# A change to a kernel

A Trainium2 kernel in raw Bass. Each change is traced through the code before it is run; then its result is given, and at the end why.

## The inputs

From the reference program:

~~~python
kernel_name = 'mk_gnn_resnorm_d1_gnn_r8_6d634c'
_drawn_inputs = setup_inputs
def setup_inputs(seed: int=0):
    np.random.seed(seed)
    _w = jnp.asarray
    def _rec_inputs():
        import jax
        import jax.numpy as jnp
        _gk = jax.random.key(seed)
        x = -0.000202 + 1 * jax.random.normal(jax.random.fold_in(_gk, 1), (12500, 64), jnp.float32)
        src = jax.random.randint(jax.random.fold_in(_gk, 2), (400000,), 0, 12500, jnp.int32)
        dst = jnp.minimum((12500 * jax.random.uniform(jax.random.fold_in(_gk, 3), (400000,)) ** 2.0).astype(jnp.int32), 99999)
        _o = jnp.argsort(dst, stable=True)
        src = src[_o]
        dst = dst[_o]
        edge_attr_64 = -8.47137e-05 + 0.99988 * jax.random.normal(jax.random.fold_in(_gk, 11), (400000, 64), jnp.float32)
        return (x, src, dst, edge_attr_64)
    x, src, dst, edge_attr_64 = _rec_inputs()
    def _L0_gnn_setup():
        import jax, jax.numpy as jnp
        import numpy as np
        D = 64
        N_ATOMS = 12500
        N_BONDS = 187500
        def _gated_mlp(x, W1, b1, W2, b2, G1, g1, G2, g2):
            h = jax.nn.silu(x @ W1 + b1)
            h = jax.nn.silu(h @ W2 + b2)
            g = jax.nn.silu(x @ G1 + g1)
            g = jax.nn.sigmoid(g @ G2 + g2)
            return h * g
        key = jax.random.key(seed)
        ks = jax.random.split(key, 8)
        s = 1.0 / np.sqrt(D)
        return {'atom_features': jax.random.normal(ks[0], (N_ATOMS, D), jnp.float32), 'bond_features': jax.random.normal(ks[1], (N_BONDS, D), jnp.float32), 'W1': jax.random.normal(ks[2], (D, D), jnp.float32) * s, 'b1': jnp.zeros((D,), jnp.float32), 'W2': jax.random.normal(ks[3], (D, D), jnp.float32) * s, 'b2': jnp.zeros((D,), jnp.float32), 'G1': jax.random.normal(ks[4], (D, D), jnp.float32) * s, 'g1': jnp.zeros((D,), jnp.float32), 'G2': jax.random.normal(ks[5], (D, D), jnp.float32) * s, 'g2': jnp.zeros((D,), jnp.float32), 'bond_atom_indices': jax.random.randint(ks[6], (N_BONDS, 2), 0, N_ATOMS, jnp.int32)}
    _L0_gnn_all = _L0_gnn_setup()
    _L0_gnn_in = {k: v for k, v in _L0_gnn_all.items() if k in ('W1', 'b1', 'W2', 'b2', 'G1', 'g1', 'G2', 'g2')}
    del _L0_gnn_all
    return {'x': x, 'src': src, 'dst': dst, 'edge_attr_64': edge_attr_64, 'L0_gnn_W1': _L0_gnn_in['W1'], 'L0_gnn_b1': _L0_gnn_in['b1'], 'L0_gnn_W2': _L0_gnn_in['W2'], 'L0_gnn_b2': _L0_gnn_in['b2'], 'L0_gnn_G1': _L0_gnn_in['G1'], 'L0_gnn_g1': _L0_gnn_in['g1'], 'L0_gnn_G2': _L0_gnn_in['G2'], 'L0_gnn_g2': _L0_gnn_in['g2']}
def setup_inputs(seed=0):
    import zlib
    import numpy as np
    out = dict(_drawn_inputs(seed))
    spreads = {'L0_gnn_b1': (0.0, 0.1),
     'L0_gnn_b2': (0.0, 0.1),
     'L0_gnn_g1': (0.0, 0.327),
     'L0_gnn_g2': (0.0, 0.1)}
    factors = {}
    for name, (base, spread) in spreads.items():
        noise = np.random.default_rng([zlib.crc32(name.encode()), seed]).standard_normal(out[name].shape)
        drawn = base * np.exp(spread * noise) if base else spread * noise
        out[name] = jnp.asarray(drawn.astype(out[name].dtype))
    for name, factor in factors.items():
        out[name] = (out[name] * factor).astype(out[name].dtype)
    return out
~~~

## The kernel

This version passes the check below. Lines that stand in the diff are not repeated here, as marked.

~~~python
import numpy as np
import concourse.bass as bass
from concourse import mybir
from contextlib import ExitStack
P = 128
D = 64
NODES = 12500
EDGES = 400000
TILE = 128
TILES = 4
HALF = TILE * TILES
CHUNK = 2 * HALF
BODY = 4
CHUNKS = -(-EDGES // (CHUNK * BODY)) * BODY
HALVES = 2 * CHUNKS
HALF_ROWS = 112
HALF_COLS = HALVES // HALF_ROWS
WINDOW = 48
# ... lines 19 to 33 stand in the diff
        def ps(name, shape):
# ... lines 35 to 41 stand in the diff
        bias_rest = sb("bias_rest", [1, 2, P])
        bias_part = sb("bias_part", [1, 3, P], bf16)
        bias_rows = sb("bias_rows", [P, TILES, P], bf16)
# ... lines 45 to 51 stand in the diff
        msg = [sb(f"msg{s}", [P, 2 * TILES, 2, D]) for s in range(2)]
# ... lines 53 to 63 stand in the diff
        sq = [sb(f"sq{s}", [P, FINAL, D]) for s in range(2)]
        stat = sb("stat", [P, 4, BLOCKS])
# ... lines 66 to 114 stand in the diff
                  .then_inc(stored, 16)
            sp.wait_ge(stored, 16 * FINALS)
        @block.gpsimd
        def _(pool):
            pool.memset(ones[:, :], 1.0).then_inc(consts, 1)
            pool.iota(iota[:, :], [[1, WINDOW]], base=0, channel_multiplier=0,
                      allow_small_or_imprecise_dtypes=True).then_inc(consts, 1)
            pool.memset(fold[:, :], 0.0).then_inc(consts, 1)
            pool.wait_ge(consts, 3)
            for h in range(2):
# ... lines 125 to 137 stand in the diff
                pool.wait_ge(rest_ready, c + 1)
                pool.tensor_tensor(msg_low[s % 2][:, :, 0, :], rest, upper(rest), ALU.subtract)\
# ... lines 140 to 146 stand in the diff
                    pool.wait_ge(var_ready, f - 1)
                pool.tensor_tensor(sq[f % 2][:, :, :], y[f % 2][:, :, :], y[f % 2][:, :, :], ALU.mult)\
                    .then_inc(squared, 1)
        @block.scalar
# ... lines 151 to 200 stand in the diff
            whole = bias_in[:, :]
            for k in range(3):
                dve.tensor_copy(bias_part[:, k, :], whole).then_inc(bias_step, 1)
                dve.wait_ge(bias_step, 2 * k + 2)
                if k < 2:
                    dve.tensor_tensor(bias_rest[:, k, :], whole, bias_part[:, k, :], ALU.subtract)\
# ... lines 207 to 256 stand in the diff
                    .broadcast_to([P, FINAL, D])
            def centre(f):
                cols = slice(f * FINAL, (f + 1) * FINAL)
                yf = y[f % 2]
                dve.wait_ge(fold_done, f + 1)
                if f >= 2:
                    dve.wait_ge(squared, f - 1)
                    dve.wait_ge(normed, f - 1)
                dve.scalar_tensor_tensor(yf[:, :, :], x_n[:, cols, :], 2.0,
                                         p_seg[f % 2][:, 0:FINAL * D].rearrange("p (b d) -> p b d", d=D),
                                         ALU.mult, ALU.add).then_inc(y_ready, 1)
                dve.wait_ge(y_ready, f + 1)
                dve.tensor_reduce(stat[:, 0, cols], yf[:, :, :], AX.X, ALU.add).then_inc(mean_ready, 1)
                dve.wait_ge(mean_ready, 2 * f + 1)
                dve.tensor_scalar(stat[:, 3, cols], stat[:, 0, cols], 1.0 / D, None, ALU.mult).then_inc(mean_ready, 1)
                dve.wait_ge(mean_ready, 2 * f + 2)
                dve.tensor_tensor(yf[:, :, :], yf[:, :, :], spread(3, f), ALU.subtract).then_inc(centred, 1)
            def norm(f):
# ... lines 275 to 309 stand in the diff
                for t in range(2 * TILES):
                    h, i = divmod(t, TILES)
# ... lines 312 to 352 stand in the diff
                for b in range(FINAL):
                    n = f * FINAL + b
                    last = pe.matmul(p_seg[f % 2][:, b * D:(b + 1) * D], sums[:, n * P:(n + 1) * P], fold[:, :],
                                     start=True, stop=True, skip_group_check=True)
                last.then_inc(fold_done, 1)
def kernel(x, src, dst, edge_attr_64, L0_gnn_W1, L0_gnn_b1, L0_gnn_W2, L0_gnn_b2,
           L0_gnn_G1, L0_gnn_g1, L0_gnn_G2, L0_gnn_g2):
    import concourse.bacc as bacc
    from concourse.bass_utils import run_bass_kernel_spmd
    f32 = np.float32
    e = np.zeros((CHUNKS * CHUNK, D), f32)
    e[:EDGES] = np.asarray(edge_attr_64)
    d = np.full((CHUNKS * CHUNK,), NODES, np.int32)
    d[:EDGES] = np.asarray(dst)
    n = np.zeros((NODES_PAD, D), f32)
    n[:NODES] = np.asarray(x)
    w1g1 = np.concatenate([np.asarray(L0_gnn_W1), np.asarray(L0_gnn_G1)], 1)
    arrays = {
        "x_nodes": n.reshape(BLOCKS, P, D).transpose(1, 0, 2),
        "x_edges": e.reshape(CHUNKS, 2, HALF, D).transpose(1, 3, 0, 2).reshape(P, CHUNKS, HALF),
        "dst_halves": d.reshape(HALF_ROWS, HALF_COLS, HALF),
        "dst_tiles": d.reshape(HALVES, TILES, TILE).transpose(2, 0, 1),
        "w_first": w1g1,
        "w_second": np.concatenate([np.asarray(L0_gnn_W2), np.asarray(L0_gnn_G2)], 0),
        "b_first": np.concatenate([np.asarray(L0_gnn_b1), np.asarray(L0_gnn_g1)]).reshape(P, 1),
        "b_second": np.concatenate([np.asarray(L0_gnn_b2), np.asarray(L0_gnn_g2)]).reshape(1, P),
    }
    arrays = {k: np.ascontiguousarray(v) for k, v in arrays.items()}
    nc = bacc.Bacc("TRN2", target_bir_lowering=False, num_devices=1)
    args = [nc.dram_tensor(k, v.shape, mybir.dt.from_np(v.dtype), kind="ExternalInput").ap()
            for k, v in arrays.items()]
    out = nc.dram_tensor("out", (P, BLOCKS, D), mybir.dt.float32, kind="ExternalOutput").ap()
    build(nc, *args, out)
    r = run_bass_kernel_spmd(nc, [arrays], core_ids=[0])
    return np.ascontiguousarray(r.results[0]["out"].transpose(1, 0, 2).reshape(NODES_PAD, D)[:NODES])
~~~

## The check

Each version is built for the chip and then run in the instruction-level simulator with its race detector on. The run must end, and the outputs must be finite and agree with the reference within bounds. A version can fail by a data race, a semaphore race, a deadlock, NaN or inf, wrong values, a read of memory that it has not written, or a refusal by the build. The simulator fills memory that was never written with NaN and refuses most reads of bytes that still belong to an earlier tile.

## Change 1, to the kernel above

~~~diff
--- before.py
+++ after.py
@@ -19,15 +19,30 @@
 BLOCKS = -(-NODES // P)
 NODES_PAD = BLOCKS * P
 SUM_COLS = -(-NODES_PAD // WINDOW) * WINDOW
+LEAD = 3
+SLOTS = 4
 WINDOWS = SUM_COLS // WINDOW
 LAST_BASE = SUM_COLS - WINDOW
 FINAL = 7
 FINALS = BLOCKS // FINAL
 EPS = 1e-5
 assert HALF_ROWS * HALF_COLS == HALVES and FINALS * FINAL == BLOCKS and CHUNKS % BODY == 0
-def build(nc, x_nodes, x_edges, dst_halves, dst_tiles, w_first, w_second, b_first, b_second, out):
-    fp32, bf16, i32 = mybir.dt.float32, mybir.dt.bfloat16, mybir.dt.int32
+def build(nc, x_nodes, x_edges, dst_halves, dst_tiles, first_weights, second_weights, b_first, b_second, out):
+    fp32, fp32r, bf16, i32 = mybir.dt.float32, mybir.dt.float32r, mybir.dt.bfloat16, mybir.dt.int32
     ALU, ACT, AX = mybir.AluOpType, mybir.ActivationFunctionType, mybir.AxisListType
+    def exists(c):
+        return not isinstance(c, int) or 0 <= c < CHUNKS
+    def wait(eng, sem, value):
+        if not isinstance(value, int) or value > 0:
+            eng.wait_ge(sem, value)
+    def pipeline(eng, step):
+        for s in range(-LEAD, BODY):
+            step(0, s)
+        with eng.Fori(1, CHUNKS // BODY - 1) as j:
+            for s in range(BODY):
+                step(j, s)
+        for s in range(BODY + LEAD):
+            step(CHUNKS // BODY - 1, s)
     with ExitStack() as ctx:
         def sb(name, shape, dt=fp32):
             return ctx.enter_context(nc.sbuf_tensor(name, shape, dt))
@@ -35,7 +50,9 @@
             return ctx.enter_context(nc.psum_tensor(name, shape, fp32))
         def sem(name):
             return ctx.enter_context(nc.semaphore(name))
-        w1g1 = sb("w1g1", [P, 2, P])
+        w1g1 = sb("w1g1", [P, P])
+        w1g1_high = sb("w1g1_high", [P, P], fp32r)
+        w1g1_low = sb("w1g1_low", [P, P], fp32r)
         w2g2 = sb("w2g2", [P, P])
         b1g1 = sb("b1g1", [P, 1])
         bias_in = sb("bias_in", [1, P])
@@ -45,7 +62,8 @@
         ones = sb("ones", [P, P], bf16)
         iota = sb("iota", [P, WINDOW])
         fold = sb("fold", [P, D])
-        x_in = [sb(f"x_in{s}", [P, HALF]) for s in range(BODY)]
+        x_in = [sb(f"x_in{s}", [P, HALF]) for s in range(SLOTS)]
+        x_parts = [sb(f"x_parts{s}", [P, 2, HALF], fp32r) for s in range(2)]
         hidden = [sb(f"hidden{s}", [P, 2, HALF]) for s in range(2)]
         silu = [sb(f"silu{s}", [P, 2 * TILES, D]) for s in range(2)]
         gate = [sb(f"gate{s}", [P, 2 * TILES, D]) for s in range(2)]
@@ -53,11 +71,15 @@
         msg_low = [sb(f"msg_low{s}", [P, 2 * TILES, 2, D], bf16) for s in range(2)]
         onehot = [sb(f"onehot{s}", [P, 2 * TILES, WINDOW], bf16) for s in range(2)]
         dst_h = sb("dst_h", [HALF_ROWS, HALF_COLS, HALF], i32)
-        least = sb("least", [HALF_ROWS, HALF_COLS])
-        base_h = sb("base_h", [HALF_ROWS, HALF_COLS], i32)
-        dst_t = sb("dst_t", [P, CHUNKS * 2, TILES], i32)
+        ends = sb("ends", [HALF_ROWS, 3, HALF_COLS])
+        base_span = sb("base_span", [HALF_ROWS, 2, HALF_COLS], i32)
+        dst_t = sb("dst_t", [P, HALVES, TILES], i32)
         base = sb("base", [P, HALVES], i32)
-        rel = sb("rel", [P, CHUNKS * 2, TILES])
+        span = sb("span", [1, HALVES], i32)
+        chunk_span = sb("chunk_span", [1, CHUNKS], i32)
+        most_span = sb("most_span", [1, 1], i32)
+        rel = sb("rel", [P, HALVES, TILES])
+        target = sb("target", [P, 2, TILES])
         sums = sb("sums", [P, SUM_COLS])
         x_n = sb("x_n", [P, BLOCKS, D])
         y = [sb(f"y{s}", [P, FINAL, D]) for s in range(2)]
@@ -66,49 +88,63 @@
         p_first = [ps(f"p_first{s}", [P, 2, HALF]) for s in range(2)]
         p_second = ps("p_second", [P, 2 * TILES, 2, D])
         p_seg = [ps(f"p_seg{s}", [P, 512]) for s in range(2)]
-        base_dram = nc.dram_tensor("base_scratch", (HALF_ROWS, HALF_COLS), i32, kind="Internal").ap()
-        weights_in = sem("weights_in")
-        x_loaded = [sem(f"x_loaded{s}") for s in range(BODY)]
-        bias_in_sem = sem("bias_loaded")
+        scratch = nc.dram_tensor("base_span_scratch", (2, HALF_ROWS, HALF_COLS), i32, kind="Internal").ap()
+        weights_in, bias_in_sem = sem("weights_in"), sem("bias_loaded")
+        x_loaded = [sem(f"x_loaded{s}") for s in range(SLOTS)]
         dst_h_in, dst_t_in = sem("dst_h_in"), sem("dst_t_in")
-        base_out, base_in = sem("base_out"), sem("base_in")
+        base_out, base_in, span_in = sem("base_out"), sem("base_in"), sem("span_in")
         x_n_in = sem("x_n_in")
-        consts = sem("consts")
-        bias_step, bias_moved, bias_ready = sem("bias_step"), sem("bias_moved"), sem("bias_ready")
-        weights_zero = sem("weights_zero")
-        msg_low_zero = sem("msg_low_zero")
+        consts, weights_zero, weights_split = sem("consts"), sem("weights_zero"), sem("weights_split")
+        bias_step, bias_moved = sem("bias_step"), sem("bias_moved")
+        msg_low_zero, sums_zero = sem("msg_low_zero"), sem("sums_zero")
+        ends_step, base_ready, rel_ready, spans_ready = sem("ends_step"), sem("base_ready"), sem("rel_ready"), sem("spans_ready")
+        high_ready, parts_ready = sem("high_ready"), sem("parts_ready")
+        first_done, hidden_ready = sem("first_done"), sem("hidden_ready")
+        second_done, silu_ready, gate_ready = sem("second_done"), sem("silu_ready"), sem("gate_ready")
+        onehot_ready, msg_ready = sem("onehot_ready"), sem("msg_ready")
         rest_ready, low_ready = sem("rest_ready"), sem("low_ready")
-        least_step = sem("least_step")
-        base_ready = sem("base_ready")
-        rel_ready = sem("rel_ready")
-        sums_zero = sem("sums_zero")
-        first_done, hidden_ready = sem("first_done"), sem("hidden_ready")
-        second_done = sem("second_done")
-        silu_ready, gate_ready = sem("silu_ready"), sem("gate_ready")
-        onehot_ready, msg_ready = sem("onehot_ready"), sem("msg_ready")
         seg_done, sums_added = sem("seg_done"), sem("sums_added")
-        fold_done = sem("fold_done")
-        y_ready, mean_ready, centred = sem("y_ready"), sem("mean_ready"), sem("centred")
-        squared, var_ready, std_ready = sem("squared"), sem("var_ready"), sem("std_ready")
-        var_ready_step = sem("var_sum_ready")
+        w_x, w_high, w_parts, w_first = sem("sweep_x"), sem("sweep_high"), sem("sweep_parts"), sem("sweep_first")
+        w_hidden, w_second, w_silu, w_gate = sem("sweep_hidden"), sem("sweep_second"), sem("sweep_silu"), sem("sweep_gate")
+        w_msg, w_rest, w_low = sem("sweep_msg"), sem("sweep_rest"), sem("sweep_low")
+        w_target, w_onehot, w_seg, w_added = sem("sweep_target"), sem("sweep_onehot"), sem("sweep_seg"), sem("sweep_added")
+        swept = sem("swept")
+        fold_done, y_ready, mean_ready, centred = sem("fold_done"), sem("y_ready"), sem("mean_ready"), sem("centred")
+        squared, var_sum, var_ready, std_ready = sem("squared"), sem("var_sum"), sem("var_ready"), sem("std_ready")
         rstd_ready, normed = sem("rstd_ready"), sem("normed")
         stored = sem("stored")
+        def sweep(eng, chunk_work, sems):
+            eng.wait_ge(spans_ready, 3)
+            most = eng.value_load(most_span[0:1, 0:1])
+            with eng.If(most > WINDOW - 1):
+                with eng.Fori(0, CHUNKS) as c:
+                    wide = eng.value_load(chunk_span[0:1, bass.ds(c, 1)])
+                    with eng.If(wide > WINDOW - 1):
+                        chunk_work(c)
+                    with eng.Else():
+                        for sem, by in sems:
+                            eng.sem_inc(sem, by)
         block = ctx.enter_context(nc.Block())
         @block.sync
         def _(sp):
-            sp.dma_start(x_in[0][:, :], x_edges[:, 0, :]).then_inc(x_loaded[0], 16)
-            for c in range(1, BODY):
-                sp.dma_start(x_in[c][:, :], x_edges[:, c, :]).then_inc(x_loaded[c], 16)
+            for s in range(SLOTS):
+                sp.dma_start(x_in[s][:, :], x_edges[:, s, :]).then_inc(x_loaded[s], 16)
             sp.wait_ge(bias_step, 6)
             for k in range(3):
-                for i in range(TILES):
-                    sp.dma_start(bias_rows[k:k + 1, i, :], bias_part[0:1, k, :]).then_inc(bias_moved, 16)
-            with sp.Fori(1, CHUNKS // BODY) as j:
-                for s in range(BODY):
-                    sp.wait_ge(first_done, j * BODY + (s + 1 - BODY))
-                    sp.dma_start(x_in[s][:, :], x_edges[:, bass.ds(j * BODY + s, 1), :].rearrange("p a n -> p (a n)"))\
+                sp.dma_start(bias_rows[k:k + 1, :, :],
+                             bias_part[0:1, k:k + 1, :].broadcast_to([1, TILES, P])).then_inc(bias_moved, 16)
+            sp.dma_start(x_n[:, :, :], x_nodes).then_inc(x_n_in, 16)
+            with sp.Fori(1, CHUNKS // SLOTS) as j:
+                for s in range(SLOTS):
+                    sp.wait_ge(parts_ready, (j * SLOTS + (s + 1 - SLOTS)) * 2)
+                    sp.dma_start(x_in[s][:, :], x_edges[:, bass.ds(j * SLOTS + s, 1), :].rearrange("p a n -> p (a n)"))\
                       .then_inc(x_loaded[s], 16)
-            sp.dma_start(x_n[:, :, :], x_nodes).then_inc(x_n_in, 16)
+            def chunk_work(c):
+                sp.wait_ge(w_added, c * WINDOWS + 1)
+                sp.dma_start(x_in[0][:, :], x_edges[:, bass.ds(c, 1), :].rearrange("p a n -> p (a n)"))\
+                  .then_inc(w_x, 16)
+            sp.wait_ge(sums_added, HALVES)
+            sweep(sp, chunk_work, [(w_x, 16)])
             for f in range(FINALS):
                 sp.wait_ge(normed, f + 1)
                 sp.dma_start(out[:, f * FINAL:(f + 1) * FINAL, :], x_n[:, f * FINAL:(f + 1) * FINAL, :])\
@@ -125,13 +161,13 @@
                 pool.affine_select(out=fold[:, :], in_=fold[:, :], compare_op=ALU.not_equal, fill=0.5,
                                    base=-D * h, pattern=[[-1, D]], channel_multiplier=1).then_inc(consts, 1)
                 pool.wait_ge(consts, 4 + h)
-            pool.memset(sums[:, :], 0.0).then_inc(sums_zero, 1)
             for s in range(2):
                 pool.memset(msg_low[s][:, :, :, :], 0.0).then_inc(msg_low_zero, 1)
+            pool.memset(sums[:, :], 0.0).then_inc(sums_zero, 1)
             pool.wait_ge(msg_low_zero, 2)
             def upper(ap):
                 return ap.bitcast(bf16).rearrange("p t (d two) -> p t d two", two=2)[:, :, :, 1]
-            def split(c, s):
+            def split(c, s, msg_ready, rest_ready, low_ready):
                 pool.wait_ge(msg_ready, c + 1)
                 whole, rest = msg[s % 2][:, :, 0, :], msg[s % 2][:, :, 1, :]
                 pool.tensor_tensor(rest, whole, upper(whole), ALU.subtract).then_inc(rest_ready, 1)
@@ -140,7 +176,8 @@
                     .then_inc(low_ready, 1)
             with pool.Fori(0, CHUNKS // BODY) as j:
                 for s in range(BODY):
-                    split(j * BODY + s, s)
+                    split(j * BODY + s, s, msg_ready, rest_ready, low_ready)
+            sweep(pool, lambda c: split(c, 0, w_msg, w_rest, w_low), [(w_rest, 1), (w_low, 1)])
             for f in range(FINALS):
                 pool.wait_ge(centred, f + 1)
                 if f >= 2:
@@ -151,50 +188,61 @@
         def _(act):
             act.dma_start(b1g1[:, :], b_first).then_inc(weights_in, 16)
             act.dma_start(bias_in[:, :], b_second).then_inc(bias_in_sem, 16)
-            act.wait_ge(weights_zero, 2)
+            for h in range(2):
+                act.dma_start(w1g1[h * D:(h + 1) * D, :], first_weights).then_inc(weights_in, 16)
+            act.dma_start(dst_h[:, :, :], dst_halves).then_inc(dst_h_in, 16)
+            act.wait_ge(weights_zero, 1)
             for h in range(2):
                 rows = slice(D * h, D * h + D)
-                act.dma_start(w1g1[rows, h, :], w_first).then_inc(weights_in, 16)
-                act.dma_start(w2g2[rows, rows], w_second[rows, :]).then_inc(weights_in, 16)
-            act.dma_start(dst_h[:, :, :], dst_halves).then_inc(dst_h_in, 16)
+                act.dma_start(w2g2[rows, rows], second_weights[rows, :]).then_inc(weights_in, 16)
             act.dma_start(dst_t[:, :, :], dst_tiles).then_inc(dst_t_in, 16)
-            act.wait_ge(base_ready, 1)
-            act.dma_start(base_dram, base_h[:, :]).then_inc(base_out, 16)
+            act.wait_ge(base_ready, 2)
+            act.dma_start(scratch.rearrange("k r h -> r k h"), base_span[:, :, :]).then_inc(base_out, 16)
             act.wait_ge(base_out, 16)
-            act.dma_start(base[:, :], base_dram.rearrange("a b -> (a b)").partition_broadcast(P))\
+            act.dma_start(base[:, :], scratch[0].rearrange("r h -> (r h)").partition_broadcast(P))\
                .then_inc(base_in, 16)
+            act.dma_start(span[:, :], scratch[1:2].rearrange("k r h -> k (r h)")).then_inc(span_in, 16)
             act.wait_ge(weights_in, 80)
-            def first(c, s, wait_free=True):
-                act.wait_ge(first_done, c + 1)
-                if wait_free:
-                    act.wait_ge(second_done, c - 1)
+            def high(s, high_ready):
+                for h in range(2):
+                    rows = slice(D * h, D * h + D)
+                    act.activation(x_parts[s % 2][rows, h, :], x_in[s % SLOTS][rows, :], ACT.Copy)\
+                       .then_inc(high_ready, 1)
+            def first(s, hidden_ready):
                 act.activation(hidden[s % 2][:, :, :], p_first[s % 2][:, :, :], ACT.Silu, bias=b1g1[:, 0:1])\
                    .then_inc(hidden_ready, 1)
-            def second(c, s, wait_free=True):
-                act.wait_ge(second_done, c + 1)
-                if wait_free:
-                    act.wait_ge(msg_ready, c - 1)
+            def second(s, silu_ready, gate_ready):
                 act.activation(silu[s % 2][:, :, :], p_second[:, :, 0, :], ACT.Silu).then_inc(silu_ready, 1)
                 act.activation(gate[s % 2][:, :, :], p_second[:, :, 1, :], ACT.Tanh, scale=0.5).then_inc(gate_ready, 1)
-            first(0, 0, False)
-            for c in range(BODY):
-                first(c + 1, c + 1, c >= 1)
-                second(c, c, c >= 2)
-            with act.Fori(1, CHUNKS // BODY - 1) as j:
-                for s in range(BODY):
-                    first(j * BODY + (s + 1), s + 1)
-                    second(j * BODY + s, s)
-            for c in range(CHUNKS - BODY, CHUNKS):
-                if c + 1 < CHUNKS:
-                    first(c + 1, c + 1)
-                second(c, c)
+            def step(j, s):
+                c = j * BODY + s
+                if exists(c + 1):
+                    wait(act, first_done, c + 2)
+                    wait(act, second_done, c)
+                    first(s + 1, hidden_ready)
+                if exists(c + 3):
+                    act.wait_ge(x_loaded[(s + 3) % SLOTS], j * 16 + 16 * ((s + 3) // SLOTS + 1))
+                    wait(act, first_done, c + 2)
+                    high(s + 3, high_ready)
+                if exists(c):
+                    act.wait_ge(second_done, c + 1)
+                    wait(act, msg_ready, c - 1)
+                    second(s, silu_ready, gate_ready)
+            pipeline(act, step)
+            def chunk_work(c):
+                act.wait_ge(w_x, c * 16 + 16)
+                high(0, w_high)
+                act.wait_ge(w_first, c + 1)
+                first(0, w_hidden)
+                act.wait_ge(w_second, c + 1)
+                second(0, w_silu, w_gate)
+            sweep(act, chunk_work, [(w_high, 2), (w_hidden, 1), (w_silu, 1), (w_gate, 1)])
             for f in range(FINALS):
                 act.wait_ge(var_ready, f + 1)
                 act.activation(stat[:, 2, f * FINAL:(f + 1) * FINAL], stat[:, 1, f * FINAL:(f + 1) * FINAL], ACT.Sqrt)\
                    .then_inc(std_ready, 1)
         @block.vector
         def _(dve):
-            dve.memset(w1g1[:, :, :], 0.0).then_inc(weights_zero, 1)
             dve.memset(w2g2[:, :], 0.0).then_inc(weights_zero, 1)
             dve.memset(bias_rows[:, :, :], 0.0).then_inc(bias_step, 1)
             dve.wait_ge(bias_in_sem, 16)
@@ -207,50 +255,102 @@
                        .then_inc(bias_step, 1)
                     dve.wait_ge(bias_step, 2 * k + 3)
                     whole = bias_rest[:, k, :]
-            dve.wait_ge(dst_h_in, 16)
-            dve.tensor_reduce(least[:, :], dst_h[:, :, :], AX.X, ALU.min).then_inc(least_step, 1)
-            dve.wait_ge(least_step, 1)
-            dve.tensor_scalar(base_h[:, :], least[:, :], 0.0, float(LAST_BASE), ALU.max, ALU.min)\
-               .then_inc(base_ready, 1)
-            dve.wait_ge(dst_t_in, 16)
-            dve.wait_ge(base_in, 16)
-            dve.tensor_tensor(rel[:, :, :], dst_t[:, :, :],
-                              base[:, :].rearrange("p (h o) -> p h o", o=1).broadcast_to([P, HALVES, TILES]),
-                              ALU.subtract).then_inc(rel_ready, 1)
-            dve.wait_ge(rel_ready, 1)
-            dve.wait_ge(consts, 5)
-            dve.wait_ge(sums_zero, 1)
-            def message(c, s, wait_free=True):
-                if wait_free:
-                    dve.wait_ge(seg_done, c - 1)
+            dve.wait_ge(weights_in, 80)
+            dve.tensor_copy(w1g1_high[:, :], w1g1[:, :]).then_inc(weights_split, 1)
+            dve.wait_ge(weights_split, 1)
+            dve.tensor_tensor(w1g1_low[:, :], w1g1[:, :], w1g1_high[:, :].bitcast(fp32), ALU.subtract)\
+               .then_inc(weights_split, 1)
+            def low(s, parts_ready):
+                for h in range(2):
+                    rows, other = slice(D * h, D * h + D), slice(D - D * h, 2 * D - D * h)
+                    dve.tensor_tensor(x_parts[s % 2][other, h, :], x_in[s % SLOTS][rows, :],
+                                      x_parts[s % 2][rows, h, :].bitcast(fp32), ALU.subtract)\
+                       .then_inc(parts_ready, 1)
+            def hot(s, relative, onehot_ready):
                 dve.tensor_tensor(onehot[s % 2][:, :, :],
                                   iota[:, :].rearrange("p (o w) -> p o w", o=1).broadcast_to([P, 2 * TILES, WINDOW]),
-                                  rel[:, bass.ds(c * 2, 2), :].rearrange("p h (i o) -> p (h i) o", o=1)
+                                  relative.rearrange("p h (i o) -> p (h i) o", o=1)
                                   .broadcast_to([P, 2 * TILES, WINDOW]),
                                   ALU.is_equal).then_inc(onehot_ready, 1)
-                dve.wait_ge(silu_ready, c + 1)
-                dve.wait_ge(gate_ready, c + 1)
+            def message(s, msg_ready):
                 dve.scalar_tensor_tensor(msg[s % 2][:, :, 0, :], gate[s % 2][:, :, :], 1.0, silu[s % 2][:, :, :],
                                          ALU.add, ALU.mult).then_inc(msg_ready, 1)
-            def add(c, s, wait_last=True):
-                starts = [dve.value_load(base[0:1, bass.ds(c * 2 + h, 1)], min_val=0, max_val=LAST_BASE)
-                          for h in range(2)]
-                dve.wait_ge(seg_done, c + 1)
-                for h in range(2):
-                    if h or wait_last:
-                        dve.wait_ge(sums_added, c * 2 + h)
-                    dve.tensor_tensor(sums[:, bass.ds(starts[h], WINDOW)], sums[:, bass.ds(starts[h], WINDOW)],
-                                      p_seg[s % 2][:, h * WINDOW:(h + 1) * WINDOW], ALU.add)\
-                       .then_inc(sums_added, 1)
-            message(0, 0, False)
-            for c in range(1, BODY):
-                message(c, c, c >= 2)
-                add(c - 1, c - 1, c >= 2)
-            with dve.Fori(1, CHUNKS // BODY) as j:
-                for s in range(BODY):
-                    message(j * BODY + s, s)
-                    add(j * BODY + (s - 1), s - 1)
-            add(CHUNKS - 1, CHUNKS - 1)
+            def step(j, s):
+                c = j * BODY + s
+                if exists(c + 3):
+                    dve.wait_ge(high_ready, (c + 4) * 2)
+                    wait(dve, first_done, c + 2)
+                    low(s + 3, parts_ready)
+                if s == 0 and isinstance(j, int) and j == 0:
+                    windows()
+                if exists(c):
+                    wait(dve, seg_done, c - 1)
+                    hot(s, rel[:, bass.ds(c * 2, 2), :], onehot_ready)
+                if exists(c - 2):
+                    starts = [dve.value_load(base[0:1, bass.ds(c * 2 + (h - 4), 1)], min_val=0, max_val=LAST_BASE)
+                              for h in range(2)]
+                    dve.wait_ge(seg_done, c - 1)
+                    for h in range(2):
+                        wait(dve, sums_added, c * 2 + (h - 4))
+                        dve.tensor_tensor(sums[:, bass.ds(starts[h], WINDOW)], sums[:, bass.ds(starts[h], WINDOW)],
+                                          p_seg[s % 2][:, h * WINDOW:(h + 1) * WINDOW], ALU.add)\
+                           .then_inc(sums_added, 1)
+                if exists(c):
+                    dve.wait_ge(silu_ready, c + 1)
+                    dve.wait_ge(gate_ready, c + 1)
+                    message(s, msg_ready)
+            def windows():
+                dve.wait_ge(dst_h_in, 16)
+                dve.tensor_reduce(ends[:, 0, :], dst_h[:, :, :], AX.X, ALU.min).then_inc(ends_step, 1)
+                dve.tensor_reduce(ends[:, 1, :], dst_h[:, :, :], AX.X, ALU.max).then_inc(ends_step, 1)
+                dve.wait_ge(ends_step, 2)
+                dve.tensor_scalar(ends[:, 2, :], ends[:, 0, :], 0.0, float(LAST_BASE), ALU.max, ALU.min)\
+                   .then_inc(ends_step, 1)
+                dve.wait_ge(ends_step, 3)
+                dve.tensor_copy(base_span[:, 0, :], ends[:, 2, :]).then_inc(base_ready, 1)
+                dve.tensor_tensor(base_span[:, 1, :], ends[:, 1, :], ends[:, 2, :], ALU.subtract)\
+                   .then_inc(base_ready, 1)
+                dve.wait_ge(dst_t_in, 16)
+                dve.wait_ge(base_in, 16)
+                dve.tensor_tensor(rel[:, :, :], dst_t[:, :, :],
+                                  base[:, :].rearrange("p (h o) -> p h o", o=1).broadcast_to([P, HALVES, TILES]),
+                                  ALU.subtract).then_inc(rel_ready, 1)
+                dve.wait_ge(span_in, 16)
+                dve.tensor_reduce(chunk_span[:, :], span[:, :].rearrange("p (c h) -> p c h", h=2), AX.X, ALU.max)\
+                   .then_inc(spans_ready, 1)
+                dve.wait_ge(spans_ready, 1)
+                dve.tensor_reduce(most_span[:, :], chunk_span[:, :], AX.X, ALU.max).then_inc(spans_ready, 2)
+                dve.wait_ge(rel_ready, 1)
+                dve.wait_ge(consts, 5)
+                dve.wait_ge(sums_zero, 1)
+            pipeline(dve, step)
+            def chunk_work(c):
+                dve.wait_ge(w_high, c * 2 + 2)
+                low(0, w_parts)
+                halves = bass.ds(c * 2, 2)
+                dve.tensor_scalar(target[:, :, :], rel[:, halves, :], float(WINDOW), float(1 << 20),
+                                  ALU.is_lt, ALU.mult).then_inc(w_target, 1)
+                dve.wait_ge(w_target, c * (2 + WINDOWS) + 1)
+                dve.tensor_tensor(target[:, :, :], target[:, :, :], dst_t[:, halves, :], ALU.add).then_inc(w_target, 1)
+                dve.wait_ge(w_silu, c + 1)
+                dve.wait_ge(w_gate, c + 1)
+                message(0, w_msg)
+                with dve.Fori(0, WINDOWS) as w:
+                    n = c * WINDOWS + w
+                    dve.wait_ge(w_target, c * (2 + WINDOWS) + w + 2)
+                    hot(0, target[:, :, :], w_onehot)
+                    dve.wait_ge(w_onehot, n + 1)
+                    dve.tensor_scalar(target[:, :, :], target[:, :, :], float(WINDOW), None, ALU.subtract)\
+                       .then_inc(w_target, 1)
+                    dve.wait_ge(w_seg, n + 1)
+                    window = bass.ds(w * WINDOW, WINDOW)
+                    dve.tensor_tensor(sums[:, window], sums[:, window], p_seg[0][:, 0:WINDOW], ALU.add)\
+                       .then_inc(w_added, 1)
+            dve.wait_ge(sums_added, HALVES)
+            dve.sem_inc(w_added, 1)
+            sweep(dve, chunk_work, [(w_parts, 2), (w_target, 2 + WINDOWS), (w_msg, 1), (w_onehot, WINDOWS),
+                                    (w_added, WINDOWS)])
+            dve.drain().then_inc(swept, 1)
             dve.wait_ge(x_n_in, 16)
             def spread(row, f):
                 return stat[:, row, f * FINAL:(f + 1) * FINAL].rearrange("p (b o) -> p b o", o=1)\
@@ -275,35 +375,30 @@
                 cols = slice(f * FINAL, (f + 1) * FINAL)
                 yf = y[f % 2]
                 dve.wait_ge(squared, f + 1)
-                dve.tensor_reduce(stat[:, 0, cols], sq[f % 2][:, :, :], AX.X, ALU.add).then_inc(var_ready_step, 1)
-                dve.wait_ge(var_ready_step, f + 1)
+                dve.tensor_reduce(stat[:, 0, cols], sq[f % 2][:, :, :], AX.X, ALU.add).then_inc(var_sum, 1)
+                dve.wait_ge(var_sum, f + 1)
                 dve.tensor_scalar(stat[:, 1, cols], stat[:, 0, cols], 1.0 / D, EPS, ALU.mult, ALU.add)\
                    .then_inc(var_ready, 1)
                 dve.wait_ge(std_ready, f + 1)
                 dve.reciprocal(stat[:, 3, cols], stat[:, 2, cols]).then_inc(rstd_ready, 1)
                 dve.wait_ge(rstd_ready, f + 1)
                 dve.tensor_tensor(x_n[:, cols, :], yf[:, :, :], spread(3, f), ALU.mult).then_inc(normed, 1)
-            for f in range(FINALS):
-                centre(f)
-                norm(f)
+            for f in range(FINALS + 1):
+                if f < FINALS:
+                    centre(f)
+                if f:
+                    norm(f - 1)
         @block.tensor
         def _(pe):
-            pe.wait_ge(weights_in, 80)
+            pe.wait_ge(weights_split, 2)
             pe.wait_ge(consts, 5)
-            pe.wait_ge(bias_moved, 48 * TILES)
-            def first(c, s, loads, wait_free=True):
-                pe.wait_ge(x_loaded[s % BODY], loads)
-                if wait_free:
-                    pe.wait_ge(hidden_ready, c - 1)
+            def first(s, first_done):
                 for h in range(2):
-                    last = pe.matmul(p_first[s % 2][:, h, :], w1g1[:, h, :], x_in[s % BODY][:, :],
-                                     start=True, stop=True)
+                    for k, w in enumerate((w1g1_high, w1g1_low)):
+                        last = pe.matmul(p_first[s % 2][:, h, :], w[:, :], x_parts[s % 2][:, h, :],
+                                         start=(k == 0), stop=(k == 1))
                 last.then_inc(first_done, 1)
-            def second(c, s, wait_free=True):
-                pe.wait_ge(hidden_ready, c + 1)
-                if wait_free:
-                    pe.wait_ge(silu_ready, c)
-                    pe.wait_ge(gate_ready, c)
+            def second(s, second_done):
                 for h in range(2):
                     pe.matmul(p_second[:, h * TILES:(h + 1) * TILES, :, :], ones[:, :], bias_rows[:, :, :],
                               start=True, stop=False, skip_group_check=True)
@@ -312,41 +407,51 @@
                     last = pe.matmul(p_second[:, t, :, :], hidden[s % 2][:, h, i * TILE:(i + 1) * TILE],
                                      w2g2[:, :], start=False, stop=True, skip_group_check=True)
                 last.then_inc(second_done, 1)
-            def segment(c, s, wait_free=True):
-                pe.wait_ge(onehot_ready, c + 1)
-                pe.wait_ge(low_ready, c + 1)
-                if wait_free:
-                    pe.wait_ge(sums_added, 2 * c - 2)
-                for h in range(2):
-                    window = p_seg[s % 2][:, h * WINDOW:(h + 1) * WINDOW]
-                    for i in range(TILES):
-                        t = h * TILES + i
-                        parts = msg[s % 2][:, t, :, :].rearrange("p k d -> p (k d)").bitcast(bf16)\
-                            .rearrange("p (d two) -> p d two", two=2)[:, :, 1]
-                        pe.matmul(window, parts, onehot[s % 2][:, t, :], start=(i == 0), stop=False,
-                                  skip_group_check=True)
-                        last = pe.matmul(window, msg_low[s % 2][:, t, :, :], onehot[s % 2][:, t, :],
-                                         start=False, stop=(i == TILES - 1), skip_group_check=True)
+            def segment(s, windows, seg_done):
+                for t in range(2 * TILES):
+                    n = t // TILES if windows == 2 else 0
+                    window = p_seg[s % 2][:, n * WINDOW:(n + 1) * WINDOW]
+                    tiles = 2 * TILES // windows
+                    parts = msg[s % 2][:, t, :, :].rearrange("p k d -> p (k d)").bitcast(bf16)\
+                        .rearrange("p (d two) -> p d two", two=2)[:, :, 1]
+                    pe.matmul(window, parts, onehot[s % 2][:, t, :], start=(t % tiles == 0), stop=False,
+                              skip_group_check=True)
+                    last = pe.matmul(window, msg_low[s % 2][:, t, :, :], onehot[s % 2][:, t, :],
+                                     start=False, stop=(t % tiles == tiles - 1), skip_group_check=True)
                 last.then_inc(seg_done, 1)
-            first(0, 0, 16, False)
-            first(1, 1, 16, False)
-            second(0, 0, False)
-            for c in range(BODY):
-                first(c + 2, c + 2, 16 * ((c + 2) // BODY + 1))
-                second(c + 1, c + 1)
-                segment(c, c, c >= 2)
-            with pe.Fori(1, CHUNKS // BODY - 1) as j:
-                for s in range(BODY):
-                    first(j * BODY + (s + 2), s + 2, j * 16 + 16 * ((s + 2) // BODY + 1))
-                    second(j * BODY + (s + 1), s + 1)
-                    segment(j * BODY + s, s)
-            for c in range(CHUNKS - BODY, CHUNKS):
-                if c + 2 < CHUNKS:
-                    first(c + 2, c + 2, 16 * ((c + 2) // BODY + 1))
-                if c + 1 < CHUNKS:
-                    second(c + 1, c + 1)
-                segment(c, c)
-            pe.wait_ge(sums_added, 2 * CHUNKS)
+            def step(j, s):
+                c = j * BODY + s
+                if exists(c + 2):
+                    pe.wait_ge(parts_ready, (c + 3) * 2)
+                    wait(pe, hidden_ready, c + 1)
+                    first(s + 2, first_done)
+                if exists(c + 1):
+                    if isinstance(j, int) and c == -1:
+                        pe.wait_ge(bias_moved, 48)
+                    pe.wait_ge(hidden_ready, c + 2)
+                    wait(pe, silu_ready, c + 1)
+                    wait(pe, gate_ready, c + 1)
+                    second(s + 1, second_done)
+                if exists(c - 1):
+                    pe.wait_ge(onehot_ready, c)
+                    pe.wait_ge(low_ready, c)
+                    wait(pe, sums_added, c * 2 - 4)
+                    segment(s - 1, 2, seg_done)
+            pipeline(pe, step)
+            def chunk_work(c):
+                pe.wait_ge(w_parts, c * 2 + 2)
+                first(0, w_first)
+                pe.wait_ge(w_hidden, c + 1)
+                second(0, w_second)
+                with pe.Fori(0, WINDOWS) as w:
+                    n = c * WINDOWS + w
+                    pe.wait_ge(w_low, c + 1)
+                    pe.wait_ge(w_onehot, n + 1)
+                    pe.wait_ge(w_added, n + 1)
+                    segment(0, 1, w_seg)
+            pe.wait_ge(sums_added, HALVES)
+            sweep(pe, chunk_work, [(w_first, 1), (w_second, 1), (w_seg, WINDOWS)])
+            pe.wait_ge(swept, 1)
             for f in range(FINALS):
                 if f >= 2:
                     pe.wait_ge(y_ready, f - 1)
~~~

### Trace

1. Hunks in diff order:
 - Header: adds `LEAD = 3`, `SLOTS = 4`, `exists`, `wait` and `pipeline`.
 - Buffers: `w1g1` becomes [P, P]. New are fp32r `w1g1_high`, `w1g1_low` and `x_parts`, plus `ends`, `base_span`, `span`, `chunk_span`, `most_span` and `target`.
 - Semaphores: a new set including `high_ready`, `parts_ready`, `weights_split`, `ends_step`, `spans_ready`, `swept` and the sweep group. DRAM `scratch` holds base and span.
 - `sweep`: value loads, If/Else and Fori on each engine.
 - sync: four slots, a broadcast bias DMA, refills gated by `parts_ready`, sweep loads.
 - gpsimd: `split` takes its semaphores as arguments and is also run in the sweep.
 - scalar: weight DMAs, `base_ready` wait, scratch DMAs, `high`, `first`, `second`, pipeline and sweep.
 - vector: weight split, `low`, `hot`, `message`, `windows`, pipeline and sweep; finals skewed by one.
 - tensor: fp32r `first`, `second`, `segment`, pipeline and sweep.

2. Constants. `CHUNKS` = ceil(400000/4096)*4 = 392, `HALVES` = 784, `HALF_COLS` = 7, `BLOCKS` = 98. `SUM_COLS` = 262*48 = 12576, so `WINDOWS` = 262 and `LAST_BASE` = 12528. The largest SBUF items are `sums` 50304 bytes, `x_n` 25088, `dst_h` 14336, and `dst_t` and `rel` 12544 each. With the rest the total is about 184 KB per partition, clear of the roughly 208 KiB usable. PSUM holds 4 + 2 + 2 banks, exactly eight, as before.

3. Weights. `b1g1` gives 16, the two `w1g1` loads 32 and the two `w2g2` loads 32, so `weights_in` reaches 80. ScalarE waits `weights_zero` 1 before the `w2g2` loads, and the first DVE instruction, `dve.memset(w2g2[:, :], 0.0)`, gives it. `w1g1` is wholly written by its two loads and needs no zeroing. DVE waits 80, then splits with a wait between its two instructions. `pe.wait_ge(weights_split, 2)` covers both, so the PE prologue is satisfied.

4. Bias. `bias_step` reaches 6: the memset, three copies and two subtractions. SP then issues three DMAs, giving 48, matching `pe.wait_ge(bias_moved, 48)`. Each covers [1, 4, 128] on both sides. The old count of 48*TILES belonged to twelve DMAs.

5. Split arithmetic. For h=0, `high` writes rows 0:64 of `x_parts` and `low` writes rows 64:128 from `x_in` rows 0:64. For h=1 the two swap. Both weight copies hold the same matrix in each row half, so K=128 sums high and low parts against each weight part. The two SBUF inputs of `low` start in the same quadrant (0 or 64). The formula is sound.

6. Startup of ScalarE, in program order after its weight DMAs:
 `act.dma_start(dst_h...)`, `act.wait_ge(weights_zero, 1)`, the `w2g2` loads, `act.dma_start(dst_t...)`, then `act.wait_ge(base_ready, 2)`.
 Only afterwards come the scratch DMAs, `act.wait_ge(weights_in, 80)` and `pipeline(act, step)`. Who increments `base_ready`? The only increments are in `windows()` on DVE: the `tensor_copy` into `base_span[:, 0, :]` and the `tensor_tensor` into `base_span[:, 1, :]`.

7. Startup of DVE. After the weight split it enters `pipeline(dve, step)`, whose first loop is `for s in range(-LEAD, BODY)`, so the first call is `step(0, -3)`. There c = -3 and `exists(c + 3)` is `exists(0)`, true. The line `dve.wait_ge(high_ready, (c + 4) * 2)` is a wait for 2. `windows()` is guarded by `s == 0 and isinstance(j, int) and j == 0`, so it comes only in the fourth call, after waits for `high_ready` 2, 4 and 6, and after the wait for 8 inside that call itself.

8. Question: can `high_ready` reach 2 without `base_ready`? It is incremented only by `high(s + 3, high_ready)` inside the ScalarE `step`. The sweep's call passes `w_high` instead. The ScalarE pipeline comes after `act.wait_ge(base_ready, 2)`, and no `high` call precedes it. The whole ScalarE block up to the pipeline is printed. ScalarE therefore holds at `base_ready` 0 of 2, while DVE holds at `high_ready` 0 of 2.

9. Could either wait be bypassed? Each engine has one in-order instruction stream; the Trainium skill (Architecture, The Big Picture) gives each engine its own sequencer and program counter, synchronised only through semaphores. Both waits have integer values and are emitted unconditionally. No other engine increments either semaphore: GpSimd raises `consts`, `msg_low_zero` and `sums_zero`, and SP raises only DMA semaphores. The cycle closes on every schedule.

10. The other engines at that point. PE passes its prologue and its first step does no work until `parts_ready` reaches 2, which comes from `low`, behind the blocked DVE wait. GpSimd waits for `msg_ready` 1. SP finishes four edge loads, the bias moves and the `x_n` load, then waits for `parts_ready` (1*4 + 0 + 1 - 4) * 2 = 2. All five engines stall.

11. Steady state, had it been reached: the `high` for chunk 4 would overwrite `x_parts[0]`. ScalarE in step c=1 waits `first_done` 3, which covers chunk 2 in that slot. Slot `(1 + 3) % 4` = 0 waits for 0*16 + 16*(4//4 + 1) = 32, the second load. The SP refill of slot 0 waits for `parts_ready` 2, after both `low` reads of chunk 0, and each `low` follows `high`. That schedule holds.

12. `segment` of chunk 2 would write `p_seg[0]` after `sums_added` 2*3 - 4 = 2, at PE c=3, which covers chunk 0's two additions. DVE adds chunk c-2 after `seg_done` c-1. These counts close, so no earlier race is visible there.

13. Sweep. Its dynamic control flow and increments such as `WINDOWS` = 262 depend on builder behaviour that the printed lines do not settle. A build refusal of this, or of an fp32r operand, is possible but nothing printed establishes it.

14. Weighing: the ScalarE/DVE cycle is certain on every schedule and comes before any edge chunk is computed. The accesses before it are ordered by `weights_zero`, `bias_in_sem`, `bias_step`, `weights_in`, `weights_split` and `consts`, so no race precedes it. The forecast is a deadlock, with ScalarE on `base_ready` and DVE on `high_ready`.

Verdict before the run: it deadlocks (chance of passing: 3 in 100).

### Result

The version deadlocked.

~~~text
DeadlockException: Deadlock detected!
simulate(): machine quiescent with 27 timeline(s) still parked — deadlock:
  core 0 I-1509: parked on SemWait { wait: SyncWait { sync_type: semaphore, id: 124, ant_name: Some("parts_ready"), wait_mode: sem_ge_imm, wait_value: Some(2), wait_reg: None }, receive_overhead_ns: 29 }
  core 0 I-207: parked on SemWait { wait: SyncWait { sync_type: semaphore, id: 131, ant_name: Some("msg_ready"), wait_mode: sem_ge_reg, wait_value: None, wait_reg: Some("Pool_tmp_204") }, receive_overhead_ns: 35 }
  core 0 I-2212: parked on SemWait { wait: SyncWait { sync_type: semaphore, id: 124, ant_name: Some("parts_ready"), wait_mode: sem_ge_reg, wait_value: None, wait_reg: Some("SP_tmp_70") }, receive_overhead_ns: 0 }
[cut]
~~~

## Trying a fix

Steps 6 to 9 already found this cycle between `base_ready` and `high_ready`. The message's two `parts_ready` waits for 2 and the `msg_ready` wait by Pool are stalls downstream of it, as step 10 lists. The repair runs `windows()` before the vector pipeline, so `base_ready` needs no `high`.

~~~diff
--- before.py
+++ after.py
@@ -282,6 +282,4 @@
                     wait(dve, first_done, c + 2)
                     low(s + 3, parts_ready)
-                if s == 0 and isinstance(j, int) and j == 0:
-                    windows()
                 if exists(c):
                     wait(dve, seg_done, c - 1)
@@ -324,4 +322,5 @@
                 dve.wait_ge(consts, 5)
                 dve.wait_ge(sums_zero, 1)
+            windows()
             pipeline(dve, step)
             def chunk_work(c):
~~~

`windows()` needs only index DMAs issued before ScalarE's `base_ready` wait, the scratch DMAs issued after it, and GpSimd's constants. Its two `base_ready` increments release ScalarE, whose `high` calls then serve `low`. No count or buffer changes, and `rel` is still ready before the first `hot`. The main risk is a fault hidden behind the deadlock, such as the split-precision numbers or the sweep control flow; the pipeline counts close when recounted. Chance of passing: 87 in 100.

The patched version passed the check.

The run confirms that the cycle is gone; the patched version was not run on a chip. The patch cures the fault and gives up the overlap of the first `low` calls with the index work. Another place to break the cycle would be SP: it could issue the scratch DMAs, with the waits they need, before its refill loop. For I-2212 the message prints `wait_value: None`; its 2 comes from step 10's arithmetic. The printed part of the message shows neither the `base_ready` wait nor the `high_ready` wait; the code and the passing patch bear out the cycle.

## Why change 1 failed

The rule comes from the code: an engine's stream cannot pass a wait whose only increments lie behind another engine's wait that only later instructions of the first stream can satisfy.

In the passing kernel VectorE computed `base_h` behind waits on `bias_in_sem`, `bias_step`, `dst_h_in` and `least_step` alone. ScalarE issued both loads among them before its `base_ready` wait. A chip would hang too, since the Trainium skill has its engines synchronise only through semaphores; that was not run.

The trace in hindsight. The forecast of a deadlock was right. Steps 6 to 9 decided it.

One false detail is in step 10: TensorE's "first step does no work until `parts_ready` reaches 2". At c = -3 its `step` contains no wait or work at all, because `exists(-1)` is false; the wait for 2 comes at c = -2. The stall named is the same. The list in step 9 is also too short: GpSimd raises `rest_ready`, `low_ready`, `squared` and sweep semaphores too, and SP's sweep has a plain `sem_inc` of `w_x`. None of these is `base_ready` or `high_ready`, so its conclusion stands.

The result settles the build doubt of step 13: the kernel was built, fp32r operands and sweep included. The patched version then ran the pipeline to the end with values within bounds, which agrees with steps 5, 11 and 12. Its pass does not show whether the sweep's inner body was entered, since that depends on the spans in the data.

To carry over. When work on one engine is moved behind new waits, as into a software pipeline's lead-in, list the waits now ahead of it and check that no engine supplying them must first wait, directly or through others, for that work's result.
